# A change to a kernel

A Trainium2 kernel in raw Bass. Each change is traced through the code before it is run; then its result is given, and at the end why.

## The inputs

The reference program's inputs, by name, type and shape:

~~~text
x: float32 [3125, 160]
src: int32 [103125]
dst: int32 [103125]
edge_attr_4: float32 [103125, 4]
edge_attr_64: float32 [103125, 64]
node_vec1: float32 [3125, 1]
L0_gnn_lin1_ws: float32 [64, 64]
L0_gnn_lin1_wv: float32 [32, 32]
L0_gnn_fc_w1: float32 [64, 64]
L0_gnn_fc_w2: float32 [64, 224]
L0_gnn_sc_ws: float32 [64, 96]
L0_gnn_sc_wv: float32 [32, 32]
L0_gnn_lin2_ws: float32 [96, 96]
L0_gnn_lin2_wv: float32 [128, 32]
L1_gnn_W1: float32 [64, 64]
L1_gnn_W2: float32 [32, 64]
L1_gnn_W3: float32 [64, 32]
L1_gnn_W4: float32 [32, 32]
L1_gnn_W5: float32 [32, 32]
L1_gnn_Ws: float32 [64, 64]
L1_gnn_Wv: float32 [32, 32]
~~~

## The kernel

This version passes the check below. Parts that the changes do not touch are left out, as marked.

~~~python
import numpy as np
from contextlib import ExitStack
import concourse.bass as bass
from concourse import mybir
F32 = mybir.dt.float32
I32 = mybir.dt.int32
ALU = mybir.AluOpType
ACT = mybir.ActivationFunctionType
AXX = mybir.AxisListType.X
RMAX = bass.bass_isa.ReduceOp.max
P = 128
N = 3125
E = 103125
NT = -(-N // P)
NPAD = NT * P
S_CH, V_CH = 64, 32
VC = 3 * V_CH
D = S_CH + VC
W_N = 2 * S_CH + 3 * V_CH
S_OUT = 96
PRE = S_OUT + VC
TILES = 7
CHUNKS = ((0, 4), (4, 7))
GROUP = TILES * P
UNROLL = 4
GROUPS = -(-E // GROUP)
ITERS = GROUPS // UNROLL
assert GROUPS == ITERS * UNROLL
E_PAD = GROUPS * GROUP
# ... lines 30 to 32 left out
HALVES = 2
PAIR = UNROLL // HALVES
WIN = 32
# ... lines 36 to 43 left out
S_ALL, V_ALL = S_OUT + S_CH, 2 * VC
assert S_OUT == VC
ROWS = (S_OUT, D // 2)
PLANES_OF = (((1, 3, 4), tuple(range(PLANES[0]))), (tuple(range(PLANES[1])),) * 2)
BATCH = 5
ROOT_AT = (4, 10, 14)
# ... lines 50 to 56 stand in the diff
    out_v = out.rearrange("(n p) c -> p n c", p=P)
    table_v = [t.rearrange("(n p) c -> p n c", p=P) for t in table]
    ctx = ExitStack()
    with ctx:
        def sb(name, shape, dt=F32):
            return ctx.enter_context(nc.sbuf_tensor(name, shape, dt))
        def ps(name, shape):
            return ctx.enter_context(nc.psum_tensor(name, shape, F32))
        def sem(name):
            return ctx.enter_context(nc.semaphore(name))
# ... lines 67 to 70 left out
        X = sb("X", [P, NT, D])
        H = sb("H", [P, NT, D])
# ... lines 73 to 85 left out
        turns_i = sb("turns_i", [1, 3], I32)
        zero = sb("zero", [P, 1])
        pool_sb = sb("pool_sb", [P, 2])
        eps_col = sb("eps_col", [P, 1])
        warm = sb("warm", [P, 1])
# ... lines 91 to 96 stand in the diff
        wout = sb("wout", [P, 2, D])
        wout_k = sb("wout_k", [P, 2, D])
        pair = sb("pair", [P, 2 * PLANES[1], P])
# ... lines 100 to 103 left out
        big1_sb = sb("big1_sb", [P, PLANES[1], D])
        stats = sb("stats", [P, NT, 6])
        mean_var = sb("mean_var", [P, NT, 2])
        rstd = sb("rstd", [P, NT])
# ... lines 108 to 114 stand in the diff
        work = sb("work", [P, 2 * HID + 2 * TILES * MSG])
        hid = work[:, 0:2 * HID].rearrange("p (b c) -> p b c", b=2)
        prod = work[:, 2 * HID:].rearrange("p (b t c) -> p b t c", b=2, t=TILES)
# ... lines 118 to 128 left out
        BANKS = 4
        CHUNK_N = [slice(c, min(c + 512, NPAD)) for c in range(0, NPAD, 512)]
        batches = [range(b, b + BATCH) for b in range(0, NT, BATCH)]
        x_in = [sem(f"x_in{b}") for b in range(len(batches))]
# ... lines 133 to 135 left out
        src_in = sem("src_in")
        src_seen = sem("src_seen")
        edges_in = sem("edges_in")
# ... lines 139 to 144 stand in the diff
        zero_set = sem("zero_set")
        steps_set = sem("steps_set")
        lin_ready = sem("lin_ready")
# ... lines 148 to 157 left out
        rows_out = sem("rows_out")
# ... lines 159 to 161 left out
        turns_set = sem("turns_set")
# ... lines 163 to 179 left out
        rows1_out = sem("rows1_out")
# ... lines 181 to 187 left out
        parts = [range(a, b) for a, b in zip(ROOTS, ROOTS[1:])]
        thirds = [range(t, min(t + THIRD, NT)) for t in range(0, NT, THIRD)]
        def load_feat(sp, chunk, h):
            sp.dma_start(feat[:, h, :], edge_feat[bass.ds(chunk, 1), :, :].rearrange("a p c -> (a p) c")).then_inc(feat_in[h], 16)
        def load_named(sp, layer, it):
            n = len(PICKED[layer])
            sp.dma_start(named[:, 0:n, :].rearrange("p u e -> p (u e)"),
                         (src_rows0, src_rows1)[layer][bass.ds(it, 1), :].to_broadcast([P, n * P])).then_inc(named_in[layer], 16)
        def spread(dve, tiles, n, stats_done, var_done):
            for t in tiles:
                last = nc.vector.bn_stats(stats[:, t, :], X[:, t, :])
            last.then_inc(stats_done, 1)
            dve.wait_ge(stats_done, n + 1)
            for t in tiles:
                last = nc.vector.bn_aggr(mean_var[:, t, :], stats[:, t, :])
            last.then_inc(var_done, 1)
# ... lines 204 to 207 left out
        def invert(dve, tiles, n, root_done, half_done, ready):
# ... lines 209 to 212 left out
            nc.vector.scalar_tensor_tensor(out=shift[:, at], in0=mean_var[:, at, 0], scalar=-1.0, in1=rstd[:, at],
                                           op0=ALU.mult, op1=ALU.mult).then_inc(ready, 1)
# ... lines 215 to 223 left out
        def sync_head(sp):
            sp.dma_start(X[:, 0:BATCH, :], x_v[:, 0:BATCH, :]).then_inc(x_in[0], 16)
            sp.dma_start(dst[:], dst_idx).then_inc(dst_in, 16)
            for b, tiles in enumerate(batches[1:], 1):
                sp.dma_start(X[:, tiles[0]:tiles[-1] + 1, :], x_v[:, tiles[0]:tiles[-1] + 1, :]).then_inc(x_in[b], 16)
            sp.dma_start(src[:], src_idx).then_inc(src_in, 16)
# ... lines 230 to 232 left out
            sp.dma_start(sh[:], edge_sh).then_inc(edges_in, 16)
            sp.dma_start(node_id_sb[:], node_id).then_inc(node_id_in, 16)
            load_named(sp, 0, 0)
            for b, tiles in enumerate(batches):
                at = slice(tiles[0], tiles[-1] + 1)
                sp.wait_ge(rows_ready, tiles[-1] + 1)
                sp.dma_start(table_v[0][:, at, :], H[:, at, :]).then_inc(rows_out, 16)
# ... lines 240 to 246 left out
            sp.wait_ge(turns_set, 1)
        def gpsimd_head(pool):
# ... lines 249 to 254 left out
            pool.wait_ge(turns_set, 1)
        def scalar_head(act):
            act.dma_start(lin[:], lin_sc).then_inc(lin_in, 16)
            act.dma_start(lin_k[:], lin_sc_scale).then_inc(lin_in, 16)
            act.dma_start(ident_sb[:], ident).then_inc(lin_in, 16)
            act.dma_start(a_col[:], node_vec).then_inc(a_in, 16)
            act.dma_start(iota_sb[:], iota).then_inc(iota_in, 16)
# ... lines 262 to 277 left out
            act.wait_ge(turns_set, 1)
        def turn_out(act, t):
            act.wait_ge(hT_turned, t + 1)
            nc.scalar.activation(hT[:, :, t * P:(t + 1) * P], sums[:, t % 2, 0:2 * P].rearrange("p (c n) -> p c n", c=2),
                                 ACT.Copy).then_inc(hT_ready, 1)
        def vector_head(dve):
            then = Steps(dve, setup_step)
            by_group = dst[:].rearrange("p (g t) -> p g t", t=TILES)
            def rows(tiles):
                for t in tiles:
                    dve.wait_ge(lin_done, t + 1)
                    nc.vector.tensor_scalar(H[:, t, :], banks[:, t % BANKS, 0:D], a_col[:, t:t + 1], None,
                                            ALU.mult).then_inc(rows_ready, 1)
# ... lines 291 to 298 left out
            nc.vector.tensor_tensor(lin[:], lin[:], lin_k[:], ALU.mult).then_inc(lin_ready, 1)
# ... lines 300 to 319 left out
            rows(range(13, 20))
            dve.wait_ge(both_ready, 1)
            then(nc.vector.tensor_tensor(span[:], both[0:1, 0, :], both[0:1, 1, :], ALU.add))
            then(nc.vector.tensor_reduce(turns_f[:], span[:], AXX, ALU.max))
# ... lines 324 to 331 stand in the diff
            dve.wait_ge(iota_in, 16)
            then(nc.vector.tensor_copy(steps, iota_sb[:]))
            dve.wait_ge(turns_set, 1)
        def windows(then):
            wide = [P, GROUPS, TILES]
# ... lines 337 to 341 left out
        def vector_self(dve):
# ... lines 343 to 346 left out
            nc.vector.tensor_tensor(big0_sb[:], big0_sb[:], big0_k, ALU.mult).then_inc(big0_ready, 1)
# ... lines 348 to 350 left out
        def scalar_self(act):
            for j, at in enumerate(CHUNK_N):
                act.wait_ge(sc_done[0], j + 1)
                nc.scalar.activation(acc0[:, 0, at], sums[0:S_OUT, 0, 0:at.stop - at.start], ACT.Copy).then_inc(sc_ready[0], 1)
            act.wait_ge(sc_done[1], len(CHUNK_N))
            nc.scalar.activation(acc[1][:, 0, :], zero[0:ROWS[1], :].to_broadcast([ROWS[1], ACC_W]), ACT.Copy).then_inc(acc1_clear, 1)
# ... lines 357 to 365 left out
        def tensor_head(pe):
            pe.wait_ge(lin_ready, 1)
            for t in range(NT + 1):
                if t < NT:
# ... lines 370 to 373 left out
                    nc.tensor.transpose(sums[:, t % 2, P:2 * P], H[:, t, D - P:D], ident_sb[:]).then_inc(hT_turned, 1)
                if t >= 1:
# ... lines 376 to 379 left out
                    for c, (of, cols) in enumerate(((slice(S_OUT, S_ALL), slice(0, S_CH)),
                                                    (slice(S_ALL, S_ALL + VC), slice(S_CH, D)))):
                        last = nc.tensor.matmul(banks[:, u % BANKS, cols], hT[:, c, u * P:(u + 1) * P], lin[:, of],
                                                start=True, stop=True)
                    last.then_inc(lin_done, 1)
            pe.wait_ge(turns_set, 1)
# ... lines 386 to 389 left out
        def edge_layer(layer):
            L = f"l{layer}_"
            own_weights = layer == 0
# ... lines 393 to 396 left out
            gathered = [sem(L + f"gathered{u}") for u in range(UNROLL)]
            hid_done = sem(L + "hid_done")
            silu_done = sem(L + "silu_done")
            w_done = sem(L + "w_done")
            prod_done = sem(L + "prod_done")
            hot_done = sem(L + "hot_done")
            sel_done = sem(L + "sel_done")
            agg_done = sem(L + "agg_done")
            turn_done = sem(L + "turn_done")
            lin2_done = sem(L + "lin2_done")
            lin2_copied = sem(L + "lin2_copied")
            acc_done = sem(L + "acc_done")
# ... lines 409 to 414 stand in the diff
            picked = PICKED[layer]
            picks = len(picked)
            by_pool = [TILES - (u in picked) for u in range(UNROLL)]
            def pick_after(o, s, ahead):
                u = (o + ahead) % UNROLL
                if not own_weights and u in picked and (s is None or s + ahead < GROUPS):
                    return picked.index(u), (o + ahead) // UNROLL
                return None
            found_at = sums[:, 0:1, 256:512] if own_weights else banks
# ... lines 424 to 501 stand in the diff
                        f = pool.snap(q + it)
                        for u in range(UNROLL):
# ... lines 504 to 510 stand in the diff
                    if s is None or s >= 2:
                        act.wait_ge(w_done, 2 * UNROLL * f + (2 * o - 2))
                    nc.scalar.activation(hid[:, o % 2, :], hid_ps[:], ACT.Silu,
                                         scale=float(S_CH) ** -0.5).then_inc(silu_done, 1)
                def copy(f, end):
                    act.wait_ge(lin2_done, f + end)
                    nc.scalar.activation(lin_out, lin_ps, ACT.Copy).then_inc(lin2_copied, 1)
                def put(f, i, nxt, first):
                    u = picked[i]
                    act.wait_ge(found, picks * f + (picks * nxt + i + 1))
                    if not first:
                        free = UNROLL * nxt + u + 1 - UNROLL
                        if own_weights:
# ... lines 524 to 531 stand in the diff
                                                 ACT.Copy).then_inc(acc1_clear, 1)
                        if o == 1 and (s is None or s < GROUPS):
                            put(f, 0, 0, s == 1)
                    else:
                        if s == 0:
                            put(f, 0, 0, True)
                        if pick_after(o, s, 1):
                            put(f, *pick_after(o, s, 1), s is not None and s + 1 < UNROLL)
                    if own_weights:
                        if s == 0:
                            silu(f, 0, 0)
                        if s is None or s + 1 < GROUPS:
# ... lines 544 to 551 stand in the diff
                        dve.wait_ge(agg_done, UNROLL * f + (o - 1))
                    if s != 0:
                        dve.wait_ge(sel_done, UNROLL * f + o)
                    n = tiles_of(s)
                    at = bass.ds(UNROLL * TILES * it + TILES * o, n)
# ... lines 557 to 560 left out
                    nc.vector.tensor_tensor(sel[:, o % 2, 0:n, :].rearrange("p t (k n) -> p t k n", k=4),
                                            hot[:, 0:n, :].unsqueeze(2).to_broadcast([P, n, 4, WIN]),
                                            sh[:, at, :].unsqueeze(3).to_broadcast([P, n, 4, WIN]),
                                            ALU.mult).then_inc(sel_done, 1)
                def compare(f, i, nxt, fresh):
                    if i == 0:
                        dve.wait_ge(named_in[layer], 16 * f + (16 * nxt + 16))
                    if i or not fresh:
                        dve.wait_ge(match_done, picks * f + (picks * nxt + i))
                    nc.vector.tensor_copy(wanted, named[:, i, :]).then_inc(named_read, 1)
                    dve.wait_ge(named_read, picks * f + (picks * nxt + i + 1))
                    if not fresh:
                        dve.wait_ge(found, picks * f + (picks * nxt + i + 1 - picks))
                    wide = [P, NT, P]
# ... lines 575 to 581 stand in the diff
                        ours = 16 * by_pool[u]
# ... lines 583 to 593 stand in the diff
                                       [*to.ap[0:2], [(at[1] - at[0]) * WIN, len(at)], [1, WIN]])
                    def scalars(at, h):
                        return nc.vector.tensor_tensor(blocks(at), w[:, :, h * S_CH:(h + 1) * S_CH].rearrange("p t (m c) -> p t m c", m=2),
                                                       rows[:, :, 0:S_CH].rearrange("p t (m c) -> p t m c", m=2), ALU.mult)
                    def vectors(at, j, i):
                        m = len(at)
                        nc.vector.tensor_tensor(
                            blocks(at),
                            w[:, :, 2 * S_CH + j * V_CH:2 * S_CH + (j + 1) * V_CH].unsqueeze(2).to_broadcast([P, n, m, V_CH]),
                            rows[:, :, S_CH + i * V_CH:S_CH + (i + m) * V_CH].rearrange("p t (i c) -> p t i c", i=m),
                            ALU.mult)
                    vectors(AT_W3, 0, 0)
                    vectors(AT_W4[0:2], 1, 0)
                    nc.vector.tensor_tensor(to[:, :, AT_W4[2] * WIN:(AT_W4[2] + 1) * WIN],
                                            w[:, :, 2 * S_CH + V_CH:2 * S_CH + 2 * V_CH], rows[:, :, D - V_CH:D], ALU.mult)
                    vectors(AT_W5, 2, 0)
                    scalars(AT_W1, 0)
                    scalars(AT_W2, 1).then_inc(prod_done, 1 if tiles_of(s) == TILES else 2)
                def turn(f, o, s):
                    dve.wait_ge(agg_done, UNROLL * f + (o + 1))
# ... lines 614 to 617 left out
                def accumulate(f, it, some, end):
                    at = it if end else it - 1
                    bases = [dve.value_load(place_i[0:1, bass.ds(UNROLL * at + o, 1)], min_val=0, max_val=NPAD) for o in some]
                    for o, base in zip(some, bases):
                        if o == 0:
                            dve.wait_ge(lin2_copied, f + end)
                        else:
# ... lines 625 to 631 stand in the diff
                    if s is None or s < GROUPS:
                        select(f, it, o, s)
# ... lines 634 to 642 stand in the diff
                        nc.vector.tensor_scalar(rel[:], rel[:], float(WIN), None, ALU.subtract)
                        nc.vector.tensor_scalar(place[:], place[:], float(WIN), float(NPAD), ALU.add, ALU.min)
                    if s is None or 1 <= s <= GROUPS:
                        turn(f, o - 1, None if s is None else s - 1)
                    if o >= UNROLL:
                        if o == UNROLL + 1:
# ... lines 649 to 657 stand in the diff
            def tensor(pe):
                def hidden(f, o, s):
                    half, within = divmod(o % UNROLL, PAIR)
                    if within == 0:
                        pe.wait_ge(feat_in[half], 16 * f + 16 * (o // UNROLL + 1))
                    if s != 0:
                        pe.wait_ge(silu_done, UNROLL * f + o)
                    nc.tensor.matmul(hid_ps[:], fc1_sb[:], feat[:, half, within * HID:(within + 1) * HID],
                                     start=True, stop=True).then_inc(hid_done, 1)
                def edge_weights(f, o, h, s):
                    if h == 0:
                        pe.wait_ge(silu_done, UNROLL * f + (o + 1))
                    if s is None or s >= 1:
                        pe.wait_ge(prod_done, 2 * UNROLL * f + (2 * o + h - 1))
                    a, b = CHUNKS[h]
                    for j in range(2):
                        for part, k in ((TOP, 0), (LOW, 1)):
                            if 2 * h + j < len(part) and part[2 * h + j] < tiles_of(s):
                                at = slice(k * S_CH, (k + 1) * S_CH)
                                last = nc.tensor.matmul(w_ps[:, h, part[2 * h + j] - a, 0:W_N],
# ... lines 678 to 684 stand in the diff
                        pe.wait_ge(turn_done, UNROLL * f + (o - 1))
                    if own_weights and o == 0:
                        pe.wait_ge(found_copied, f + 1)
                    if o % UNROLL == 1 and (s is None or s >= UNROLL):
                        pe.wait_ge(lin2_copied, f)
                    if not own_weights:
# ... lines 691 to 696 stand in the diff
                            pe.wait_ge(prod_done, 2 * UNROLL * f + (2 * o + (1 if j else 0) + 1))
                        first_last = dict(start=(j == 0), stop=(j == n - 1))
                        if own_weights:
                            for k in range(4):
                                c, step = PLANE_AT[k]
                                at = slice(k * WIN, (k + 1) * WIN)
                                row = prod[:, o % 2, j, c * WIN:c * WIN + step * width]
                                row = row.rearrange("p (m s n) -> p m s n", s=step, n=WIN)[:, :, 0, :]
                                last = nc.tensor.matmul(sums[at, o % 2, 0:width].rearrange("p (m n) -> p m n", n=WIN),
                                                        sel[:, o % 2, j, at], row,
# ... lines 707 to 713 stand in the diff
                        pe.wait_ge(turn_done, UNROLL * f - 1)
                    pe.wait_ge(match_done, picks * f + (picks * nxt + i + 1))
                    for t in range(NT):
                        last = nc.tensor.matmul(found_at[:, i, 0:D], match[layer][:, i, t, :], H[:, t, :],
                                                start=(t == 0), stop=(t == NT - 1))
                    last.then_inc(found, 1)
                def lin2(f, end):
                    pe.wait_ge(turn_done, UNROLL * f + UNROLL * end)
                    for r in range(2):
                        of = PLANES_OF[layer][r]
                        for m in of:
                            last = nc.tensor.matmul(lin_ps[:, r, :].rearrange("p (u n) -> p u n", n=WIN),
# ... lines 726 to 732 stand in the diff
                            find(f, 0, 0)
                        if pick_after(o, s, 1):
                            find(f, *pick_after(o, s, 1))
                    elif o == 1 and (s is None or s < GROUPS):
                        find(f, 0, 0, s == 1)
                    if own_weights:
                        if s == 0:
                            hidden(f, 0, 0)
                        if s is None or s < GROUPS:
                            edge_weights(f, o, 0, s)
                            if tiles_of(s) == TILES:
                                edge_weights(f, o, 1, s)
                        if s is None or s + 1 < GROUPS:
                            hidden(f, o + 1, None if s is None else s + 1)
# ... lines 747 to 763 stand in the diff
                if t >= BANKS:
                    pe.wait_ge(val_ready, t - BANKS + 1)
                for r in range(2):
                    last = nc.tensor.transpose(banks[:, t % BANKS, r * S_OUT:(r + 1) * S_OUT], acc0[:, r, t * P:(t + 1) * P],
                                               ident_sb[0:S_OUT, 0:S_OUT])
                last.then_inc(node0_done, 1)
            pe.wait_ge(val_ready, NT)
            pe.wait_ge(weights_ready, 1)
            for m in range(PLANES[1]):
                if m >= BANKS:
                    pe.wait_ge(comp_copied, m - BANKS + 1)
                for c in range(2):
                    last = nc.tensor.matmul(banks[:, m % BANKS, 0:D], pair[:, 2 * m + c, :], wout[:, c, :],
                                            start=(c == 0), stop=(c == 1))
                last.then_inc(comp_done, 1)
            pe.wait_ge(comp_copied, PLANES[1])
        def scalar_mid(act):
# ... lines 781 to 805 left out
            for m in range(PLANES[1]):
                act.wait_ge(comp_done, m + 1)
                nc.scalar.activation(big1_sb[:, m, :], banks[:, m % BANKS, 0:D], ACT.Copy).then_inc(comp_copied, 1)
        def vector_mid(dve):
            n = 0
            for t in range(NT + 2):
                if t < NT:
# ... lines 813 to 820 left out
                    nc.vector.scalar_tensor_tensor(
# ... lines 822 to 824 left out
                        op0=ALU.mult, op1=ALU.mult).then_inc(val_ready, 1)
                u = t - 2
                if u >= 0:
                    dve.wait_ge(x_ready, u + 1)
                    last = nc.vector.bn_stats(stats[:, u, :], X[:, u, :])
                    if u == parts[n][-1]:
                        last.then_inc(stats1_step, 1)
                        dve.wait_ge(stats1_step, n + 1)
                        for v in parts[n]:
                            last = nc.vector.bn_aggr(mean_var[:, v, :], stats[:, v, :])
                        last.then_inc(var1_step, 1)
# ... lines 836 to 845 left out
            nc.vector.tensor_tensor(wout[:], wout[:], wout_k[:], ALU.mult).then_inc(weights_ready, 1)
            dve.wait_ge(h1_ready, NT)
            nc.vector.tensor_tensor(X[:], X[:], H[:], ALU.add).then_inc(added, 1)
        def gpsimd_mid(pool):
            for t in range(NT):
                pool.wait_ge(val_ready, t + 1)
                nc.gpsimd.tensor_tensor(X[:, t, :], X[:, t, :], val[:, t % BANKS, :], ALU.add).then_inc(x_ready, 1)
        def sync_mid(sp):
            for tiles in parts:
                at = slice(tiles[0], tiles[-1] + 1)
                sp.wait_ge(h1_ready, tiles[-1] + 1)
                sp.dma_start(table_v[1][:, at, :], H[:, at, :]).then_inc(rows1_out, 16)
        def tensor_tail(pe):
            for b, tiles in enumerate(thirds):
                if b >= BANKS:
                    pe.wait_ge(y_ready, b - BANKS + 1)
                for t in tiles:
                    for r in range(2):
                        c = (t - tiles[0]) * D + r * ROWS[1]
                        last = nc.tensor.transpose(banks[:, b % BANKS, c:c + ROWS[1]], acc[1][:, r, t * P:(t + 1) * P],
                                                   ident_sb[0:ROWS[1], 0:ROWS[1]])
                last.then_inc(node1_done, 1)
        def vector_tail(dve):
            dve.wait_ge(added, 1)
            for b, tiles in enumerate(thirds):
# ... lines 871 to 873 left out
                nc.vector.scalar_tensor_tensor(out=X[:, at, :], in0=got, scalar=0.0, in1=X[:, at, :],
                                               op0=ALU.max, op1=ALU.add).then_inc(y_ready, 1)
# ... lines 876 to 882 left out
        with nc.Block() as block:
            @block.sync
            def _(sp):
# ... lines 886 to 892 left out
            def _(pool):
# ... lines 894 to 900 left out
            def _(act):
# ... lines 902 to 908 left out
            def _(dve):
# ... lines 910 to 916 left out
            def _(pe):
# ... lines 918 to 965 left out
def _node_weights(lin_s, lin_v, sc_s, sc_v):
    to = np.zeros((P, S_ALL + V_ALL), np.float32)
# ... lines 968 to 985 left out
def kernel(x, src, dst, edge_attr_4, edge_attr_64, node_vec1, L0_gnn_lin1_ws, L0_gnn_lin1_wv, L0_gnn_fc_w1,
# ... lines 987 to 990 left out
    A = lambda v: np.asarray(v)
    def pad(v, n, mode="constant"):
# ... lines 993 to 995 left out
    e_src, e_dst, e_sh = pad(src, E_PAD), pad(dst, E_PAD, "edge"), pad(edge_attr_4, E_PAD)
# ... lines 997 to 1003 left out
    lin_sc = _node_weights(A(L0_gnn_lin1_ws), A(L0_gnn_lin1_wv), A(L0_gnn_sc_ws), A(L0_gnn_sc_wv))
# ... lines 1005 to 1012 left out
    ks = np.concatenate([_ones(k_s, 64, 96), _ones(k_s * 3.0 ** -0.5, 32, 96)])
    kv = np.concatenate([_ones(k_v, 96, 32), _ones(k_v * 2.0 ** -0.5, 32, 32)])
    c0, c1 = (S_CH + V_CH) ** -0.5, (3.0 / (S_CH + 2 * V_CH)) ** 0.5
# ... lines 1016 to 1027 stand in the diff
        "edge_feat": np.ascontiguousarray(feat),
        "ident": np.eye(P, dtype=np.float32),
        "iota": np.tile(np.arange(WIN, dtype=np.float32), (P, 1)),
        "lin_sc": lin_sc,
# ... lines 1032 to 1049 left out
~~~

## The check

Each version is built for the chip and then run in the instruction-level simulator with its race detector on. The run must end, and the outputs must be finite and agree with the reference within bounds. A version can fail by a data race, a semaphore race, a deadlock, NaN or inf, wrong values, a read of memory that it has not written, or a refusal by the build. The simulator fills memory that was never written with NaN and refuses most reads of bytes that still belong to an earlier tile. The race detector takes semaphore waits and drains, with what follows from them, as order. Queue order serves between TensorE's matmuls and transposes, except in the row-tile case below; on another engine it does not order a compute instruction's write after an earlier compute instruction's read, whatever the distance. It also counts as data races, when nothing orders them, two engines on one PSUM bank and 32-partition quadrant, reads included; two matmuls from different row tiles of one tiling mode into one bank and quadrant; and two Pool instructions in which different Q7 cores both read or both write the same 16 partitions, the cores being counted from each operand's start partition. A wait on an engine's compute instruction covers its earlier compute instructions. Most reads of SBUF or PSUM bytes last written under another tensor's name are refused, padding included.

## Change 1, to the kernel above

~~~diff
--- before.py
+++ after.py
@@ -50,7 +50,17 @@
 ROOTS = (0, 11, 21, NT)
 THIRD = 3
 PICKED = ((2,), (0, 2))
-def build(nc, x, node_vec, src_idx, src_rows0, src_rows1, node_id, dst_idx, edge_sh, edge_feat, ident, iota, lin_sc, lin_sc_scale,
+PERIOD = 3
+LEAD = ITERS % PERIOD
+PERIODS = ITERS // PERIOD
+assert LEAD == PERIOD - 1
+ROW_TILES = (1, 2)
+PARTS = (48, 48, 32)
+SHARES = ((0, 12, 12, 12) + (12,) * 4 + (12, 12, 12, 8), (12,) * 8 + (12, 12, 8, 0))
+AT_ONCE = 8
+assert all(sum(n) == P for n in (PARTS, *SHARES))
+LOAD_CHECK = "a transfer with a computed address is checked against the table's end"
+def build(nc, x, node_vec, src_idx, src_rows0, src_rows1, src_by_row, node_id, dst_idx, edge_sh, edge_feat, ident, iota, lin_sc, lin_sc_scale,
           fc1, fc2, big0, big0_scale, l1_pair, l1_pair_scale, l1_out, l1_out_scale, out):
     table = [nc.dram_tensor(f"node_table_{l}", (NPAD, D), F32, kind="Internal").ap() for l in range(2)]
     x_v = x.rearrange("(n p) c -> p n c", p=P)
@@ -91,6 +101,7 @@
         ident_sb = sb("ident_sb", [P, P])
         iota_sb = sb("iota_sb", [P, WIN])
         node_id_sb = sb("node_id_sb", [P, NT])
+        by_row = [sb(f"by_row{i}", [1, P], I32) for i in range(2)]
         named = sb("named", [P, max(map(len, PICKED)), P], I32)
         lin = sb("lin", [P, S_ALL + V_ALL])
         lin_k = sb("lin_k", [P, S_ALL + V_ALL])
@@ -108,7 +119,7 @@
         shift = sb("shift", [P, NT])
         sig = sb("sig", [P, 4, S_OUT])
         val = sb("val", [P, 4, D])
-        g = sb("g", [P, UNROLL, TILES, D])
+        g = sb("g", [P, UNROLL * TILES + 2, D])
         sel = sb("sel", [P, 2, TILES, 4 * WIN])
         turned_all = sb("turned", [P, UNROLL, PLANES[0], WIN])
         lin_sb = sb("lin_sb", [S_OUT, 2, UNROLL * WIN])
@@ -139,6 +150,7 @@
         iota_in = sem("iota_in")
         node_id_in = sem("node_id_in")
         named_in = [sem(f"named_in{l}") for l in range(2)]
+        by_row_in = [[sem(f"by_row_in{l}{i}") for i in range(2)] for l in range(2)]
         big0_in = sem("big0_in")
         pair_in = sem("pair_in")
         feat_in = [sem(f"feat_in{h}") for h in range(HALVES)]
@@ -324,8 +336,7 @@
             then(nc.vector.tensor_copy(turns_i[:, 0:1], turns_f[:]))
             then(nc.vector.tensor_scalar(turns_i[:, 1:2], turns_i[:, 0:1], WIN.bit_length() - 1, None,
                                          ALU.arith_shift_right))
-            nc.vector.tensor_scalar(turns_i[:, 2:3], turns_i[:, 1:2], float(ITERS), float(ITERS),
-                                    ALU.mult, ALU.add).then_inc(turns_set, 1)
+            nc.vector.tensor_scalar(turns_i[:, 2:3], turns_i[:, 1:2], 1.0, None, ALU.add).then_inc(turns_set, 1)
             rows(range(20, NT))
             then(nc.vector.tensor_scalar(first[:], both[:, 0, :], -1.0, None, ALU.mult))
             windows(then)
@@ -409,6 +420,7 @@
             gather_begun = sem(L + "gather_begun")
             pass_left = sem(L + "pass_left")
             named_read = sem(L + "named_read")
+            row_landed = [sem(L + f"row_landed{i}") for i in range(2)]
             match_done = sem(L + "match_done")
             found = sem(L + "found")
             found_copied = sem(L + "found_copied")
@@ -424,78 +436,124 @@
             def tiles_of(s):
                 return REAL if s == GROUPS - 1 else TILES
             def passes(eng):
-                total = eng.value_load(turns_i[0:1, 2:3], min_val=ITERS, max_val=ITERS * (-(-N // WIN)))
-                return eng.Fori(0, total, ITERS)
-            def pass_over(eng, q):
-                end = eng.snap(UNROLL * q + GROUPS)
+                total = eng.value_load(turns_i[0:1, 2:3], min_val=1, max_val=-(-N // WIN))
+                return eng.Fori(0, total)
+            def pass_over(eng, r):
+                end = eng.snap(GROUPS * r + GROUPS)
                 eng.wait_ge(acc_done, end)
                 eng.sem_inc(pass_left, 1)
-            def stages(eng, q, stage, last):
-                for s in range(UNROLL):
-                    stage(q, 0, s, s)
-                with eng.Fori(1, ITERS - 1) as it:
+            def stages(eng, r, stage, last):
+                q = eng.snap(ITERS * r)
+                e = eng.snap(PERIODS * r + 0) - 1
+                for it in range(LEAD):
                     f = eng.snap(q + it)
                     for o in range(UNROLL):
-                        stage(f, it, o, None)
-                f = eng.snap(q + (ITERS - 1))
-                for s in range(GROUPS - UNROLL, last):
-                    stage(f, ITERS - 1, s - (GROUPS - UNROLL), s)
-            def sync_picks(sp):
+                        stage(f, it, o, UNROLL * it + o, it - LEAD, e, -1)
+                with eng.Fori(0, PERIODS - 1) as k:
+                    e = eng.snap(PERIODS * r + k)
+                    for p in range(PERIOD):
+                        it = eng.snap(PERIOD * k + (LEAD + p))
+                        f = eng.snap(q + it)
+                        for o in range(UNROLL):
+                            stage(f, it, o, None, p, e, k)
+                e = eng.snap(PERIODS * r + (PERIODS - 1))
+                for p in range(PERIOD):
+                    it = ITERS - PERIOD + p
+                    f = eng.snap(q + it)
+                    for s in range(UNROLL * it, UNROLL * (it + 1) if p < PERIOD - 1 else last):
+                        stage(f, it, s - UNROLL * it, s, p, e, PERIODS - 1)
+            def slot(p, u, j):
+                if u == UNROLL - 1 and j >= CHUNKS[1][0] and 0 <= p < ROW_TILES[layer]:
+                    n = j - CHUNKS[1][0]
+                    return (UNROLL * TILES - 3 + 2 * n) if p == 0 else (UNROLL * TILES - 2 + n)
+                return u * TILES + j
+            def by_row_at(p, u, j):
+                return j == TILES - 1 and u == UNROLL - 1 and 0 <= p < ROW_TILES[layer]
+            def load_by_row(eng, i, k):
+                eng.dma_start(by_row[i][:], src_by_row[bass.ds((PERIODS + 1) * i + k, 1), :]).then_inc(by_row_in[layer][i], 16)
+            def fetch_rows(eng, which, i, a, b):
+                to = slot(i, UNROLL - 1, TILES - 1)
+                for c in range(a, b, AT_ONCE):
+                    d = min(c + AT_ONCE, b)
+                    _, nodes = nc.values_load_multi_w_load_instructions(by_row[i][0:1, c:d], engines=(which,), min_val=0, max_val=N - 1,
+                                                                        skip_runtime_bounds_check_because=LOAD_CHECK)
+                    for k, node in zip(range(c, d), nodes):
+                        eng.dma_start(g[k:k + 1, to, :], table[layer][bass.ds(node, 1), :]).then_inc(row_landed[i], 16)
+            def begin_rows(eng, i, f, e, again):
+                if again:
+                    eng.wait_ge(prod_done if own_weights else agg_done, eng.snap((2 if own_weights else 1) * UNROLL * f))
+                eng.wait_ge(by_row_in[layer][i], eng.snap(16 * e + 16))
+                eng.sem_inc(pass_left, 1)
+            def sync(sp):
                 load_named(sp, layer, 0)
-                with passes(sp) as q:
-                    with sp.Fori(0, ITERS - 1) as it:
-                        more_rows(sp, sp.snap(q + it), it)
-                    f = sp.snap(q + (ITERS - 1))
-                    last_rows(sp, f)
-                    pass_over(sp, q)
-                    end = sp.snap(16 * f + 32)
-                    sp.wait_ge(named_in[layer], end)
+                load_by_row(sp, 0, 0)
+                with passes(sp) as r:
+                    q = sp.snap(ITERS * r)
+                    sp.wait_ge((rows_out, rows1_out)[layer], 16 * (len(batches), len(parts))[layer])
                     sp.sem_inc(pass_left, 1)
-            def more_rows(sp, f, it):
-                used = sp.snap(picks * f + picks)
-                nxt = sp.snap(it + 1)
-                sp.wait_ge(named_read, used)
-                load_named(sp, layer, nxt)
-            def last_rows(sp, f):
-                used = sp.snap(picks * f + picks)
-                sp.wait_ge(named_read, used)
-                load_named(sp, layer, 0)
-            def sync(sp):
-                with passes(sp) as q:
-                    with sp.Fori(0, ITERS - 1) as it:
+                    e = sp.snap(PERIODS * r)
+                    for part in range(PERIOD):
+                        sync_turn(sp, sp.snap(q + part), part, part, e, 0)
+                    with sp.Fori(1, PERIODS) as k:
+                        e = sp.snap(PERIODS * r + k)
+                        for part in range(PERIOD):
+                            it = sp.snap(PERIOD * k + part)
+                            sync_turn(sp, sp.snap(q + it), it, part, e, k)
+                    for it in range(PERIOD * PERIODS, ITERS):
                         f = sp.snap(q + it)
                         more_rows(sp, f, it)
                         for h in range(HALVES):
-                            chunk = sp.snap(HALVES * it + (HALVES + h))
-                            used = sp.snap(UNROLL * f + (h + 1) * PAIR)
-                            sp.wait_ge(hid_done, used)
-                            load_feat(sp, chunk, h)
-                    f = sp.snap(q + (ITERS - 1))
-                    last_rows(sp, f)
-                    for h in range(HALVES):
-                        used = sp.snap(UNROLL * f + (h + 1) * PAIR)
-                        sp.wait_ge(hid_done, used)
-                        load_feat(sp, h, h)
-                    pass_over(sp, q)
+                            more_feat(sp, f, it, h)
+                    pass_over(sp, r)
                     end = sp.snap(16 * f + 32)
-                    for h in range(HALVES):
-                        sp.wait_ge(feat_in[h], end)
+                    if own_weights:
+                        for h in range(HALVES):
+                            sp.wait_ge(feat_in[h], end)
                     sp.wait_ge(named_in[layer], end)
-                    sp.sem_inc(pass_left, 1)
+                    rows_end(sp, 0, r)
+            def rows_end(eng, i, r):
+                eng.wait_ge(by_row_in[layer][i], eng.snap(16 * PERIODS * r + 16 * (PERIODS + 1)))
+                eng.sem_inc(pass_left, 1)
+            def sync_turn(sp, f, it, part, e, k):
+                a, b = sum(PARTS[:part]), sum(PARTS[:part + 1])
+                some = a + (b - a) // 4
+                if part == 0:
+                    begin_rows(sp, 0, f, e, not isinstance(k, int))
+                fetch_rows(sp, mybir.EngineType.SP, 0, a, some)
+                more_rows(sp, f, it)
+                more_feat(sp, f, it, 0)
+                fetch_rows(sp, mybir.EngineType.SP, 0, some, b)
+                more_feat(sp, f, it, 1)
+                if part == PERIOD - 1:
+                    load_by_row(sp, 0, k + 1)
+            def more_feat(sp, f, it, h):
+                if own_weights:
+                    used = sp.snap(UNROLL * f + (h + 1) * PAIR)
+                    sp.wait_ge(hid_done, used)
+                    if isinstance(it, int):
+                        load_feat(sp, (HALVES * it + HALVES + h) % (HALVES * ITERS), h)
+                    else:
+                        load_feat(sp, sp.snap(HALVES * it + (HALVES + h)), h)
+            def more_rows(sp, f, it):
+                used = sp.snap(picks * f + picks)
+                sp.wait_ge(named_read, used)
+                load_named(sp, layer, (it + 1) % ITERS if isinstance(it, int) else sp.snap(it + 1))
             def gpsimd(pool):
                 def gather(f, it, u):
                     if it:
                         used = pool.snap((2 if own_weights else 1) * (UNROLL * f + (u + 1 - UNROLL)))
                         pool.wait_ge(prod_done if own_weights else agg_done, used)
                         pool.sem_inc(gather_begun, 1)
-                    tiles = min(tiles_of(UNROLL * it + u), by_pool[u])
+                    p = (it - LEAD) % PERIOD if it >= LEAD else -1
+                    tiles = min(tiles_of(UNROLL * it + u), by_pool[u] - by_row_at(p, u, TILES - 1))
                     for j in range(tiles):
                         at = TILES * (UNROLL * it + u) + j
                         nc.gpsimd.indirect_dma_start(
-                            out=g[:, u, j, :], out_offset=None, in_=table[layer],
+                            out=g[:, slot(p, u, j), :], out_offset=None, in_=table[layer],
                             in_offset=bass.IndirectOffsetOnAxis(ap=src[:, at:at + 1], axis=0),
                         ).then_inc(gathered[u], 16 * (1 if j < tiles - 1 else by_pool[u] - tiles + 1))
-                with passes(pool) as q:
+                with passes(pool) as r:
+                    q = pool.snap(ITERS * r)
                     pool.wait_ge((rows_out, rows1_out)[layer], 16 * (len(batches), len(parts))[layer])
                     pool.sem_inc(gather_begun, 1)
                     for it in range(ITERS):
@@ -504,7 +562,7 @@
                             gather(f, it, u)
                     if own_weights:
                         nc.gpsimd.tensor_tensor(pool_sb[:, 1:2], pool_sb[:, 0:1], pool_sb[:, 0:1], ALU.add)
-                    pass_over(pool, q)
+                    pass_over(pool, r)
             def scalar(act):
                 def silu(f, o, s):
                     act.wait_ge(hid_done, UNROLL * f + (o + 1))
@@ -524,8 +582,21 @@
                             act.wait_ge(prod_done, 2 * UNROLL * f + 2 * free)
                         else:
                             act.wait_ge(agg_done, UNROLL * f + free)
-                    nc.scalar.activation(g[:, u, TILES - 1, :], found_at[:, i, 0:D], ACT.Copy).then_inc(found_copied, 1)
-                def stage(f, it, o, s):
+                    nc.scalar.activation(g[:, slot(-1, u, TILES - 1), :], found_at[:, i, 0:D], ACT.Copy).then_inc(found_copied, 1)
+                def row_part(f, it, o, s, p, e, k):
+                    if ROW_TILES[layer] < 2 or o >= UNROLL or p < -1 or (p == PERIOD - 1 and s is not None):
+                        return
+                    part = (p + 1) % PERIOD
+                    tile = e if part else e + 1
+                    n = part * UNROLL + o
+                    shares = SHARES[layer]
+                    a, b = sum(shares[:n]), sum(shares[:n + 1])
+                    if b > a == 0:
+                        begin_rows(act, 1, f, tile, p >= 0)
+                    fetch_rows(act, mybir.EngineType.Activation, 1, a, b)
+                    if b > a and b == P:
+                        load_by_row(act, 1, k + 1)
+                def stage(f, it, o, s, p, e, k):
                     if own_weights:
                         if s == GROUPS - 1:
                             nc.scalar.activation(acc[1][:, 1, :], zero[0:ROWS[1], :].to_broadcast([ROWS[1], ACC_W]),
@@ -544,8 +615,13 @@
                             silu(f, o + 1, None if s is None else s + 1)
                     if o % UNROLL == own_weights and (s is None or s >= UNROLL):
                         copy(f, 1 if o >= UNROLL else 0)
-                with passes(act) as q:
-                    stages(act, q, stage, GROUPS + 2)
+                    row_part(f, it, o, s, p, e, k)
+                if ROW_TILES[layer] == 2:
+                    load_by_row(act, 1, 0)
+                with passes(act) as r:
+                    stages(act, r, stage, GROUPS + 2)
+                    if ROW_TILES[layer] == 2:
+                        rows_end(act, 1, r)
             def vector(dve):
                 def select(f, it, o, s):
                     if s is None or s >= 2:
@@ -575,7 +651,7 @@
                     nc.vector.tensor_tensor(match[layer][:, i, :, :], wanted.unsqueeze(1).to_broadcast(wide),
                                             node_id_sb[:].unsqueeze(2).to_broadcast(wide),
                                             ALU.is_equal).then_inc(match_done, 1)
-                def products(f, o, h, s):
+                def products(f, o, h, s, p, e):
                     u = o % UNROLL
                     dve.wait_ge(w_done, 2 * UNROLL * f + (2 * o + h + 1))
                     if h == 0:
@@ -583,11 +659,14 @@
                         dve.wait_ge(gathered[u], ours * f + ours * (o // UNROLL + 1))
                     elif u in picked:
                         dve.wait_ge(found_copied, picks * f + (picked.index(u) + 1))
+                    elif by_row_at(p, u, TILES - 1):
+                        dve.wait_ge(row_landed[p], 16 * P * e + 16 * P)
                     a, b = CHUNKS[h]
                     b = min(b, tiles_of(s))
                     n = b - a
                     w = w_ps[:, h, 0:n, :]
-                    rows = g[:, u, a:b, :]
+                    at = [slot(p, u, j) for j in range(a, b)]
+                    rows = g[:, at[0]:at[-1] + 1:at[1] - at[0] if n > 1 else 1, :]
                     to = prod[:, o % 2, a:b, :]
                     def blocks(at):
                         return bass.AP(to.tensor, to.offset + at[0] * WIN,
@@ -625,7 +704,7 @@
                             dve.wait_ge(acc_done, UNROLL * f + (o if end else o - UNROLL))
                         to = acc[layer][:, :, bass.ds(base, WIN)]
                         nc.vector.tensor_tensor(to, to, lin_out[:, :, o * WIN:(o + 1) * WIN], ALU.add).then_inc(acc_done, 1)
-                def stage(f, it, o, s):
+                def stage(f, it, o, s, p, e, k):
                     if s == 0:
                         dve.wait_ge(node_id_in, 16)
                         compare(f, 0, 0, True)
@@ -634,9 +713,9 @@
                         if pick_after(o, s, 2):
                             compare(f, *pick_after(o, s, 2), s is not None and s + 2 < UNROLL)
                         if own_weights:
-                            products(f, o, 0, s)
+                            products(f, o, 0, s, p, e)
                             if tiles_of(s) == TILES:
-                                products(f, o, 1, s)
+                                products(f, o, 1, s, p, e)
                             if o == UNROLL - 1 and s != GROUPS - 1:
                                 compare(f, 0, 1, False)
                     if s == GROUPS:
@@ -649,9 +728,9 @@
                             accumulate(f, it, range(UNROLL), 1)
                     elif o >= 2 and (s is None or s >= UNROLL):
                         accumulate(f, it, range(2 * (o - 2), 2 * (o - 2) + 2), 0)
-                with passes(dve) as q:
-                    stages(dve, q, stage, GROUPS + 2)
-                    pass_over(dve, q)
+                with passes(dve) as r:
+                    stages(dve, r, stage, GROUPS + 2)
+                    pass_over(dve, r)
                     dve.drain()
                     nc.vector.tensor_copy(place_i[:], place[:])
                     dve.drain()
@@ -678,7 +757,7 @@
                                                         hid[at, o % 2, (2 * h + j) * P:(2 * h + j + 1) * P], fc2_sb[at, :],
                                                         tile_position=(k * S_CH, 0), start=True, stop=True)
                     last.then_inc(w_done, 1 if tiles_of(s) == TILES else 2)
-                def aggregate(f, o, s):
+                def aggregate(f, o, s, p, e):
                     n = tiles_of(s)
                     pe.wait_ge(sel_done, UNROLL * f + (o + 1))
                     if s is None or s >= 2:
@@ -691,6 +770,8 @@
                         ours = 16 * by_pool[o % UNROLL]
                         pe.wait_ge(gathered[o % UNROLL], ours * f + ours * (o // UNROLL + 1))
                     for j in range(n):
+                        if not own_weights and by_row_at(p, o % UNROLL, j):
+                            pe.wait_ge(row_landed[p], 16 * P * e + 16 * P)
                         if not own_weights and j == by_pool[o % UNROLL]:
                             pe.wait_ge(found_copied, picks * f + (picked.index(o % UNROLL) + 1))
                         if own_weights and j in (a for a, b in CHUNKS):
@@ -707,7 +788,7 @@
                                                         tile_position=(0, k * WIN), **first_last)
                         else:
                             last = nc.tensor.matmul(sums[:, o % 2, 0:D], sel[:, o % 2, j, :],
-                                                    g[:, o % UNROLL, j, :], **first_last)
+                                                    g[:, slot(p, o % UNROLL, j), :], **first_last)
                     last.then_inc(agg_done, 1)
                 def find(f, i, nxt, first=False):
                     if own_weights and not first:
@@ -726,7 +807,7 @@
                                                     big[:, m, r * rows_of:(r + 1) * rows_of], turned_all[:, :, m, :],
                                                     start=(m == of[0]), stop=(m == of[-1]))
                     last.then_inc(lin2_done, 1)
-                def stage(f, it, o, s):
+                def stage(f, it, o, s, p, e, k):
                     before = None if s is None else s - 1
                     if not own_weights:
                         if s == 0:
@@ -747,17 +828,17 @@
                         if s == UNROLL - 1:
                             pe.wait_ge(big0_ready, 1)
                         if s is None or 1 <= s <= GROUPS:
-                            aggregate(f, o - 1, before)
+                            aggregate(f, o - 1, before, p, e)
                     else:
                         if s is None or s < GROUPS:
-                            aggregate(f, o, s)
+                            aggregate(f, o, s, p, e)
                     if o % UNROLL == own_weights and (s is None or s >= UNROLL):
                         lin2(f, 1 if o >= UNROLL else 0)
-                with passes(pe) as q:
-                    stages(pe, q, stage, GROUPS + 2)
-                    pass_over(pe, q)
+                with passes(pe) as r:
+                    stages(pe, r, stage, GROUPS + 2)
+                    pass_over(pe, r)
             e = Layer()
-            e.sync, e.gpsimd, e.scalar, e.vector, e.tensor = sync if own_weights else sync_picks, gpsimd, scalar, vector, tensor
+            e.sync, e.gpsimd, e.scalar, e.vector, e.tensor = sync, gpsimd, scalar, vector, tensor
             return e
         def tensor_mid(pe):
             for t in range(NT):
@@ -1016,12 +1097,15 @@
     inv3, inv6 = 3.0 ** -0.5, 6.0 ** -0.5
     by_turn = e_src.reshape(ITERS, UNROLL, TILES, P)[:, :, TILES - 1, :]
     picked_rows = lambda layer: np.ascontiguousarray(by_turn[:, PICKED[layer], :].reshape(ITERS, -1))
+    by_turn_last = e_src.reshape(ITERS, UNROLL, TILES, P)[:, UNROLL - 1, TILES - 1, :]
+    by_row = np.concatenate([by_turn_last[[LEAD + i + PERIOD * (k % PERIODS) for k in range(PERIODS + 1)]] for i in range(2)])
     arrays = {
         "x": pad(x, NPAD),
         "node_vec": np.ascontiguousarray(pad(node_vec1, NPAD).reshape(NT, P).T),
         "src_idx": by_edge(e_src),
         "src_rows0": picked_rows(0),
         "src_rows1": picked_rows(1),
+        "src_by_row": np.ascontiguousarray(by_row),
         "node_id": np.arange(NPAD, dtype=np.float32).reshape(NT, P).T.copy(),
         "dst_idx": by_edge(e_dst),
         "edge_sh": by_edge(e_sh),
~~~

### Trace

1. Hunks in order.
   - Constants and build: PERIOD=3, SHARES, a new input `src_by_row`.
   - Buffers: `by_row0/1` [1,128] int32; `g` becomes [P, 30, D].
   - Semaphores: `by_row_in[layer][i]`, and per layer `row_landed[i]`.
   - `turns_i[2]` now holds the pass count rather than ITERS times it.
   - `stages`, `slot`, `fetch_rows`, `begin_rows` are new. `sync_picks` disappears and a single `sync` serves both layers.
   - The Pool gather uses `slot`. ACT gets `row_part`. DVE `products` and PE `aggregate` wait on `row_landed`.
   - The final hunks build `src_by_row` and pass the new arguments.

2. Constants. GROUPS = ceil(103125/896) = 116 and ITERS = 29, so LEAD = 2 and PERIODS = 9, and the assertion LEAD = 2 holds. PARTS sum to 128. SHARES[0] gives 36+48+44 = 128 and SHARES[1] gives 96+32 = 128.

3. `stages`. The lead covers it 0,1 (s 0..7). The loop k 0..7 covers it 2..25. The end covers it 26,27,28, with s 104..117 because `last` = 118. Stage tests such as `s >= UNROLL` and `s + ahead < GROUPS` remain true for the newly integral s 4..7 and 104..111. No trip is lost.

4. `slot` for u=3, j=4,5,6: p=0 gives 25,27,29; p=1 gives 26,27,28; otherwise 25,26,27. The slice in `products`, `at[0]:at[-1]+1:step`, is 25:30:2 or 26:29:1, inside 30 slots. Could a gather overwrite a live slot of another p? These slots belong to u=3 only, and `gather` waits for `prod_done` or `agg_done` of the previous turn's group u=3. Closed.

5. SP row tile, slot 29. It is used at it = 3k+2 and fetched in turns 3k..3k+2. `begin_rows` waits `prod_done >= 8f` with f = q+3k, which covers the prior use at 3k-1. For k=0 `prod_done` is not waited on, but `pass_over` waited for `acc_done` in the pass before. The reader waits for 2048(e+1), which is all 128 transfers of 16; the next tile's transfers start only after that use. Closed for layer 0; layer 1 uses `agg_done >= 4f` in the same way.

6. Can that fetching deadlock? In turn 3k+2, layer 0, the second part follows `named_read >= f+1` (a compare at o=3 of the turn before) and `hid_done >= 4f+2` (PE stage o=0 of this turn). Neither needs the row tile, which is read at o=3, h=1. In layer 1, `named_read >= 2f+2` needs the compare at DVE o=0, again earlier than PE's use at o=3. No cycle.

7. ACT row tile, layer 1, slot 28. At it=1 (p=-1) the tile is 9r; its shares end at p=1, n=10 (o=2), before PE's o=3. Does ACT read `table[1]` without waiting for `rows1_out`? The first `begin_rows` has again=False. Before it, in the same stage (s=4, o=0), `copy` waits `lin2_done >= 1`, which follows PE's `gathered` waits on Pool DMAs issued after the `rows1_out` wait. The order is transitive. `by_row_in` counts: one initial load plus nine per pass; `rows_end` asks for 16(9r+10). They agree, and table row 19 is the last of 20.

8. `by_row` is rewritten by a DMA right after register loads of it on the same sequencer. The loads feed the addresses of row transfers issued ahead of the rewrite, so the registers are needed before it is issued. The Trainium skill does not say how register loads complete; this stays as a minor risk.

9. The removed block `sync_picks`. It began with `load_named(sp, layer, 0)`, and it was chosen only when `own_weights` was false, by `sync if own_weights else sync_picks`. The old layer 0 `sync` had no such line. The new `sync` keeps `load_named(sp, layer, 0)` unconditionally as its first line. Is layer 0's first load made elsewhere? Yes: `sync_head` has `load_named(sp, 0, 0)`, and no hunk removes it.

10. Count `named_in[0]`. Before: one load in the head, 28 in the loop, one in `last_rows`, thus 30 loads = 480. The old end wait `16 * f + 32` at f=28 is 480, an exact match. After: head 1, `sync` 1, then `more_rows` for it 0..28, thus 31 loads = 496, while the end wait is still 480. Layer 1 has one initial load plus 29 and is exact.

11. What follows in layer 0. Both initial transfers write `named[:, 0:1, :]` and increment `named_in[0]`. Between them SP's printed lines wait for `rows_ready` and `turns_set`, neither of which follows from the first transfer's completion; no printed SP line waits for `named_in[0]` there. Lines 240 to 246 of the head are left out, yet no wait there could correct the count for the later reads. The Trainium skill's DMA page states that two DMAs through the same engine are not ordered, so the two writes of `named` are unordered.

12. Readers. DVE's first `compare` waits `named_in >= 16`, which the head's transfer alone meets, and then reads `named[:, 0, :]` with `tensor_copy(wanted, ...)`. Nothing orders the second transfer's write with that read. The shift persists: at turn f the wait is 16f+16 while f+2 loads may have been issued. For turn 1 the threshold 32 is met by the two initial loads, so `compare` may read `named` while `more_rows(0)` is writing it, taking turn 0's row ids. That would give wrong rows as well as a race. The wait can also be met by different increments, which is the semaphore form of the same fault.

13. Ranking. The duplicate load in layer 0 is certain on every schedule. Its first effect is the second write of `named`, issued once `turns_set` is reached while DVE still has `rows(range(20, NT))` and `windows` to do. It clashes with the head's transfer, and then with DVE's read. The ambiguous semaphore wait comes with DVE's later `compare`, and wrong values would come later still. A data race on `named` is the likeliest first report, with a semaphore race the close alternative.

Verdict before the run: it fails with a data race (chance of passing: 6 in 100).

### Result

The version failed with a data race.

~~~text
RaceCondition: Single-core race (core 0)
WRITE(named) without proper synchronization with prior op WRITE(named) that updates named_in0 to 16, but this WRITE only waited on named_in0 >= 0. Both are SDMA packets (numbered per (queue, engine) ring, over the whole run, in the order their producers registered them): prior is packets on HWDGE queue of SP (qSPDynamicHW) engines 0,1,2,3,4,5,6,7,8,9,10,11,12,13,14,15 (#12 on engine 0); current is packets on HWDGE queue of SP (qSPDynamicHW) engines 0,1,2,3,4,5,6,7,8,9,10,11,12,13,14,15 (#25 on engine 0): same ring (engine 0), but no packet from #12 up to (not including) #25 carries DMB or WB,  [cut]
Prior Instruction I-64 :  SP DMACopy out=[dt.int32@named_set:[[256, 128], [1, 128]]] in=[dt.int32@src_rows0_dram_set:[[0, 128], [1, 128]]] queue=qSPDynamicHW mode=Copy oob_is_err=True cce_op=AluOpType.bypass single_packet=False ant_dge_precooked=True  update:S[named_in0]+=16
Current Instruction I-83 :  SP DMACopy wait:S[turns_set]>=1 out=[dt.int32@named_set:[[256, 128], [1, 128]]] in=[dt.int32@src_rows0_dram_set:[[0, 128], [1, 128]]] queue=qSPDynamicHW mode=Copy oob_is_err=True cce_op=AluOpType.bypass single_packet=False ant_dge_precooked=True  update:S[named_in0]+=16
~~~

## Trying a fix

Steps 9 to 11 found this fault. I-64 is likely the load in `sync_head`, and I-83, waiting only on `turns_set`, is `load_named(sp, layer, 0)` in `sync`; `named_in0` reaches 16 unwaited. The message is cut. Only layer 1 needs the second load, so a guard suffices.

~~~diff
--- before.py
+++ after.py
@@ -486,5 +486,6 @@
                 eng.sem_inc(pass_left, 1)
             def sync(sp):
-                load_named(sp, layer, 0)
+                if not own_weights:
+                    load_named(sp, layer, 0)
                 load_by_row(sp, 0, 0)
                 with passes(sp) as r:
~~~

Layer 0 again has one initial load and 29 later ones, 480 in all for the first pass, which matches the end wait and each `compare`. Layer 1 keeps its own first load. No new command is added. The first fault may have hidden another: the rewrite of `by_row` after register loads, or the counts of `row_landed`. The printed waits on the row slots close, so a pass is more likely than not. Chance of passing: 70 in 100.

The patched version passed the check.

The run confirms that the guard removes the race and that no second fault shows in the simulator; the patched version was not run on a chip. The patch cures the fault, gives up no overlap and keeps the whole change for both layers. The rewrite of `by_row` and the counts of `row_landed` passed with it.

## Why change 1 failed

The Trainium skill's DMA page gives the rule: one engine or queue does not order two transfers, their completion semaphore does. Before the change, layer 0's `sync` had no first load to order.

On a chip the repeat writes equal bytes. But turn 1's `compare` waits for 32, which the two initial loads meet, so nothing orders it after `more_rows` for turn 0 has landed. Stale row ids are possible there (not run).

The trace in hindsight. The forecast was right, and by the true cause. Steps 9 to 11 decided it.

Three details of the trace are false, and none touches the cause. Step 4 gives 26:29:1 as a slice in `products`. But `products` runs only under `own_weights`, that is in layer 0, where `ROW_TILES[0]` is 1 and p=1 takes the ordinary slots, so the slices for u=3, h=1 are 25:30:2 and 25:28:1. The slots 26, 27 and 28 are layer 1's, read by PE in `aggregate`. Step 13 has the second load issued while DVE still has `rows(range(20, NT))` to do. But `sync_head` first waits for `rows_ready` of the last batch, 25, which those rows complete, so only the work after them can still be pending. Step 1 calls `stages` new, but the diff rewrites an existing `stages`.

Step 11 rested partly on left-out head lines, which the message settles: it finds no wait on `named_in0` above 0 before the second write. Step 8, on `by_row` reloaded after its register loads, was left open; the pass of the patched version settles it for the simulator only. The stale read of step 12 comes from the same extra load, so the patched version does not have it.

To carry over. When two per-layer programs are merged into one, check each first line against what the head already issued for that layer, and recount the loads against every wait on their semaphore, the readers' waits as well as the end wait.
